# Staging of the item-feature blocks in the prologue: a new two-buffer layout, per-chunk load semaphores, and the placement of the pad clearing

A Trainium2 kernel in raw Bass, reviewed for correctness before it was run.

## The reference

~~~python
import numpy as np
import jax
import jax.numpy as jnp
def _softmax(x, axis=-1):
    return jax.nn.softmax(x, axis=axis)
def _gelu(x):
    return jax.nn.gelu(x, approximate=True)
def _silu(x):
    return jax.nn.silu(x)
def _sigmoid(x):
    return jax.nn.sigmoid(x)
def _layernorm(x, axis=-1, eps=1e-05):
    m = jnp.mean(x, axis=axis, keepdims=True)
    v = jnp.var(x, axis=axis, keepdims=True)
    return (x - m) / jnp.sqrt(v + eps)
def _scatter_add(tgt, idx, src, axis=0):
    return tgt.at[idx].add(src)
def _segment_sum(src, seg, n):
    return jax.ops.segment_sum(src, seg, n)
kernel_name = 'mk_adj_resnorm_d1_adj_r2_f43521'
def setup_inputs(seed: int=0):
    np.random.seed(seed)
    _w = jnp.asarray
    def _rec_inputs():
        import jax
        import jax.numpy as jnp
        _gk = jax.random.key(seed)
        x = -8.776e-05 + 1 * jax.random.normal(jax.random.fold_in(_gk, 1), (10000, 128), jnp.float32)
        _w = (1.0 + jnp.arange(10000, dtype=jnp.float32)) ** (-0.5)
        _w = _w / _w.mean()
        _pij = jnp.clip(0.0008 * _w[:, None] * _w[None, :], 0.0, 1.0)
        _a = jax.random.uniform(jax.random.fold_in(_gk, 2), (10000, 10000)) < _pij
        _a = jnp.logical_or(_a, jnp.eye(10000, dtype=bool))
        _af = _a.astype(jnp.float32)
        _af = _af * jax.random.uniform(jax.random.fold_in(_gk, 3), (10000, 10000), jnp.float32, 0.05, 1)
        adj = _af
        return (x, adj)
    x, adj = _rec_inputs()
    def _L0_gnn_setup():
        import jax, jax.numpy as jnp
        import numpy as np
        N_USER = 10000
        N_ITEM = 10000
        HID = 128
        key = jax.random.key(seed)
        k1, k2, k3, k4, k5, k6, k7 = jax.random.split(key, 7)
        scale = 1.0 / np.sqrt(HID)
        return {'user_feat': jax.random.normal(k1, (N_USER, HID), dtype=jnp.float32), 'item_feat': jax.random.normal(k2, (N_ITEM, HID), dtype=jnp.float32), 'adj': jax.random.uniform(k3, (N_USER, N_ITEM), dtype=jnp.float32), 'W_item': jax.random.uniform(k4, (HID, HID), dtype=jnp.float32, minval=-scale, maxval=scale), 'b_item': jax.random.uniform(k5, (HID,), dtype=jnp.float32, minval=-scale, maxval=scale), 'W_user': jax.random.uniform(k6, (HID, HID), dtype=jnp.float32, minval=-scale, maxval=scale), 'b_user': jax.random.uniform(k7, (HID,), dtype=jnp.float32, minval=-scale, maxval=scale)}
    _L0_gnn_all = _L0_gnn_setup()
    _L0_gnn_in = {k: v for k, v in _L0_gnn_all.items() if k in ('item_feat', 'W_item', 'b_item', 'W_user', 'b_user')}
    del _L0_gnn_all
    return {'x': x, 'adj': adj, 'L0_gnn_item_feat': _L0_gnn_in['item_feat'], 'L0_gnn_W_item': _L0_gnn_in['W_item'], 'L0_gnn_b_item': _L0_gnn_in['b_item'], 'L0_gnn_W_user': _L0_gnn_in['W_user'], 'L0_gnn_b_user': _L0_gnn_in['b_user']}
def reference(x, adj, L0_gnn_item_feat, L0_gnn_W_item, L0_gnn_b_item, L0_gnn_W_user, L0_gnn_b_user):
    import jax
    import jax.numpy as jnp
    def _L0_gnn_ref(user_feat, item_feat, adj, W_item, b_item, W_user, b_user):
        import jax, jax.numpy as jnp
        import numpy as np
        N_USER = 10000
        N_ITEM = 10000
        HID = 128
        h = item_feat @ W_item.T + b_item
        b = user_feat @ W_user.T + b_user
        return jax.nn.relu(adj @ h + b)
    x = _layernorm(x + _L0_gnn_ref(x, L0_gnn_item_feat, adj, L0_gnn_W_item, L0_gnn_b_item, L0_gnn_W_user, L0_gnn_b_user), axis=-1)
    return x
_drawn_inputs = setup_inputs
def setup_inputs(seed=0):
    import zlib
    import numpy as np
    out = dict(_drawn_inputs(seed))
    spreads = {}
    factors = {}
    for name, (base, spread) in spreads.items():
        noise = np.random.default_rng([zlib.crc32(name.encode()), seed]).standard_normal(out[name].shape)
        drawn = base * np.exp(spread * noise) if base else spread * noise
        out[name] = jnp.asarray(drawn.astype(out[name].dtype))
    for name, factor in factors.items():
        out[name] = (out[name] * factor).astype(out[name].dtype)
    return out
~~~

## The kernel before

This version passed the check below.

~~~python
from contextlib import ExitStack
import concourse.bass as bass
from concourse import mybir
FP32 = mybir.dt.float32
FP32R = mybir.dt.float32r
ALU = mybir.AluOpType
ACT = mybir.ActivationFunctionType
P = 128
SQ = 32
QUADS = P // SQ
N = 10000
D = 128
EPS = 1e-5
CHUNK_BLOCKS = [14, 14, 12, 14, 12, 12]
CHUNKS = len(CHUNK_BLOCKS)
CHUNK_AT = [sum(CHUNK_BLOCKS[:c]) for c in range(CHUNKS + 1)]
REST = N - CHUNK_AT[CHUNKS] * P
BLOCKS = CHUNK_AT[CHUNKS] + 1
RAW = 3
RAW_COLS = [448, 448, 416]
assert SQ * max(CHUNK_BLOCKS) == RAW_COLS[0]
assert SQ * (CHUNK_BLOCKS[CHUNKS - 1] + 1) == RAW_COLS[RAW - 1] and CHUNK_BLOCKS[2] == CHUNK_BLOCKS[5]
U = 2
UNITS = -(-BLOCKS // U)
WHOLE, SPLIT_G, SPLIT_V = range(3)
UNITS_G, UNITS_V = 23, 4
def kinds():
    pairs, others, out = UNITS - 1, 0, []
    every = (pairs - UNITS_G) // UNITS_V
    for u in range(pairs):
        if (u + 1) * UNITS_G // pairs > u * UNITS_G // pairs:
            out += [SPLIT_G] * U
        else:
            others += 1
            out += [SPLIT_V if others % every == 0 and others <= every * UNITS_V else WHOLE] * U
    return out + [WHOLE]
KIND = kinds()
IN_SBUF = [k for k in range(BLOCKS) if KIND[k] != SPLIT_V]
IN_PSUM = [k for k in range(BLOCKS) if KIND[k] == SPLIT_V]
SPLIT = [k for k in range(BLOCKS) if KIND[k] != WHOLE]
BY_G = [k for k in range(BLOCKS) if KIND[k] == SPLIT_G]
PLAIN = [k for k in range(BLOCKS) if KIND[k] == WHOLE]
T_SLOTS = 8
V_SLOTS = 4
S_SLOTS = 6
LAG = 5
FIRST = min(range(BLOCKS), key=lambda k: k + (LAG if k in SPLIT else -0.5))
LAST = max(range(BLOCKS), key=lambda k: k + (LAG if k in SPLIT else -0.5))
ROWS = 512
FULL = N // ROWS
NARROW = -(-(N - FULL * ROWS) // SQ) * SQ
NARROW_AT = N - NARROW
DOUBLE = FULL * ROWS - NARROW_AT
PAIRS = (FULL - 1) // 2
A_RELU, PE_TURN_OUT, V_RESIDUAL, V_STATS, V_VAR, A_ROOT, V_RSTD, V_NORM, A_STORE, A_STORED = \
    10, 11, 22, 23, 25, 29, 31, 32, 36, 42
PE_TURN_X, A_MOVE_X, PE_ADD_X = 50, 60, 66
SKEW = 44
def chunk_of(k):
    return next(c for c in range(CHUNKS) if k < CHUNK_AT[c + 1] or c == CHUNKS - 1)
def chunk_end(c):
    return BLOCKS if c == CHUNKS - 1 else CHUNK_AT[c + 1]
def seg_of(c):
    return SQ * CHUNK_BLOCKS[c] + (REST // QUADS if c == CHUNKS - 1 else 0)
def col_of(c, a):
    return CHUNK_AT[c] * P + a * seg_of(c)
def slot(among, slots, k):
    return among.index(k) % slots
def done(t, among, k):
    return len(among) * t + among.index(k) + 1
def before(t, among, slots, k):
    n = among.index(k) - slots
    if n >= 0:
        return t, among[n]
    return t - 1, [b for b in among if slot(among, slots, b) == slot(among, slots, k)][-1]
def segments(rows):
    return [(q, min(P, rows - q * P)) for q in range(-(-rows // P))]
def wait(eng, semaphore, count):
    if not isinstance(count, int) or count > 0:
        eng.wait_ge(semaphore, count)
def build(nc, x, adj, item, w_item, b_item, w_user, b_user, out):
    ctx = ExitStack()
    with ctx:
        def sb(name, shape, dtype=FP32):
            return ctx.enter_context(nc.sbuf_tensor(name, shape, dtype))
        def ps(name, shape):
            return ctx.enter_context(nc.psum_tensor(name, shape, FP32))
        def sem(name):
            return ctx.enter_context(nc.semaphore(name))
        h = sb("h", [P, len(PLAIN), D])
        h_hi = sb("h_hi", [P, len(SPLIT), D], FP32R)
        h_lo = sb("h_lo", [P, len(SPLIT), D], FP32R)
        raw = [sb(f"raw{i}", [P, ROWS // SQ, RAW_COLS[i]]) for i in range(RAW)]
        adjT = sb("adjT", [P, T_SLOTS, ROWS])
        adj_hi = sb("adj_hi", [P, S_SLOTS, ROWS], FP32R)
        adj_lo = sb("adj_lo", [P, S_SLOTS, ROWS], FP32R)
        ident = sb("ident", [P, P])
        w_raw = sb("w_raw", [P, 2, D])
        w_itemT = sb("w_itemT", [P, D])
        w_userT = sb("w_userT", [P, D])
        b_item_row = sb("b_item_row", [P, D])
        b_user_col = sb("b_user_col", [P, 1])
        eps_col = sb("eps_col", [P, 1])
        item_rest = sb("item_rest", [P, D])
        x_nat = sb("x_nat", [P, 2, ROWS // P, D])
        xT = sb("xT", [P, ROWS])
        act_out = sb("act_out", [P, ROWS])
        y = sb("y", [P, ROWS // P, D])
        stats = sb("stats", [P, ROWS // P, 6])
        mv = sb("mv", [P, ROWS // P, 2])
        std = sb("std", [P, ROWS // P])
        rstd = sb("rstd", [P, ROWS // P])
        o = sb("o", [P, 2, ROWS // P, D])
        item_stage = adjT[:, :, :].rearrange("p s (b d) -> p (s b) d", d=D)
        STAGE = T_SLOTS * ROWS // D // 2
        itemT = act_out[:, :].rearrange("p (s u d) -> p s u d", s=2, u=U)
        H_SLOTS = 2 * ROWS // D // U
        h_sum = o[:, :, :, :].rearrange("p g (s u) d -> p (g s) u d", u=U)
        acc = [ps(f"acc{i}", [P, ROWS]) for i in range(2)]
        adjT_ps = [ps(f"adjT_ps{i}", [P, ROWS]) for i in range(V_SLOTS)]
        ps_x = ps("ps_x", [P, ROWS])
        ps_o = ps("ps_o", [P, ROWS // P, D])
        ps_t = [adjT_ps[i][:, 0:U * D].rearrange("p (u d) -> p u d", u=U) for i in range(2)]
        ps_h = [adjT_ps[2 + i][:, 0:U * D].rearrange("p (u d) -> p u d", u=U) for i in range(2)]
        ident_zero = sem("ident_zero")
        ident_ready = sem("ident_ready")
        w_loaded = sem("w_loaded")
        bias_loaded = sem("bias_loaded")
        rest_zeroed = sem("rest_zeroed")
        item_loaded = [sem(f"item_loaded{i}") for i in range(2)]
        item_rest_loaded = sem("item_rest_loaded")
        w_turned = sem("w_turned")
        w_ready = sem("w_ready")
        item_turned = sem("item_turned")
        itemT_ready = sem("itemT_ready")
        h_product = sem("h_product")
        h_sum_ready = sem("h_sum_ready")
        h_hi_ready = sem("h_hi_ready")
        h_lo_ready = sem("h_lo_ready")
        consts_set = sem("consts_set")
        pad_zeroed = sem("pad_zeroed")
        raw_loaded = [sem(f"raw_loaded{i}") for i in range(RAW)]
        turned = sem("turned")
        hi_ready = sem("hi_ready")
        lo_ready_g = sem("lo_ready_g")
        lo_ready_v = sem("lo_ready_v")
        whole_used = sem("whole_used")
        split_used = sem("split_used")
        x_loaded = [sem(f"x_loaded{i}") for i in range(2)]
        x_turned = sem("x_turned")
        xT_ready = sem("xT_ready")
        x_done = sem("x_done")
        relu_done = sem("relu_done")
        out_turned = sem("out_turned")
        y_ready = sem("y_ready")
        stats_ready = sem("stats_ready")
        var_ready = sem("var_ready")
        std_ready = sem("std_ready")
        rstd_ready = sem("rstd_ready")
        o_ready = sem("o_ready")
        out_stored = [sem(f"out_stored{i}") for i in range(2)]
        block = ctx.enter_context(nc.Block())
        @block.sync
        def _(sp):
            def load_chunk(t, row0, rows, c):
                if c >= RAW:
                    wait(sp, turned, BLOCKS * t + chunk_end(c - RAW))
                else:
                    wait(sp, turned, BLOCKS * (t - 1) + chunk_end(c + RAW))
                for a in range(QUADS):
                    src = adj[bass.ds(row0, rows), col_of(c, a):col_of(c, a) + seg_of(c)]
                    sp.dma_start(raw[c % RAW][SQ * a:SQ * a + SQ, 0:rows // SQ, 0:seg_of(c)],
                                 src.rearrange("(r i) c -> i r c", i=SQ)).then_inc(raw_loaded[c % RAW], 16)
            def load_x(par, row0):
                sp.dma_start(x_nat[:, par, :, :],
                             x[bass.ds(row0, ROWS), :].rearrange("(q p) d -> p q d", p=P)
                             ).then_inc(x_loaded[par], 16)
            sp.wait_ge(item_loaded[0], 16 * QUADS)
            for c in range(RAW):
                sp.wait_ge(item_loaded[(c + 1) % 2], 16 * QUADS * ((c + 1) // 2 + 1))
                if c == RAW - 1:
                    sp.wait_ge(pad_zeroed, 1)
                load_chunk(0, 0, ROWS, c)
            load_x(0, 0)
            with sp.Fori(0, PAIRS) as i:
                for par in range(2):
                    t = 2 * i + par
                    for c in range(RAW, CHUNKS):
                        load_chunk(t, ROWS * t, ROWS, c)
                    for c in range(RAW):
                        load_chunk(t + 1, ROWS * t + ROWS, ROWS, c)
                    load_x(1 - par, ROWS * t + ROWS)
            for c in range(RAW, CHUNKS):
                load_chunk(FULL - 1, ROWS * (FULL - 1), ROWS, c)
            for c in range(RAW):
                load_chunk(FULL, NARROW_AT, NARROW, c)
            for q, rows in segments(NARROW):
                sp.dma_start(x_nat[0:rows, FULL % 2, q, :],
                             x[NARROW_AT + P * q:NARROW_AT + P * q + rows, :]).then_inc(x_loaded[FULL % 2], 16)
            for c in range(RAW, CHUNKS):
                load_chunk(FULL, NARROW_AT, NARROW, c)
        @block.gpsimd
        def _(pool):
            nc.gpsimd.memset(ident[:, :], 0.0).then_inc(ident_zero, 1)
            pool.wait_ge(ident_zero, 1)
            nc.gpsimd.affine_select(out=ident[:, :], in_=ident[:, :], compare_op=ALU.not_equal, fill=1.0,
                                    base=0, pattern=[[-1, P]], channel_multiplier=1).then_inc(ident_ready, 1)
            def blocks(t, k0, k1, rows=ROWS):
                for k in range(k0, k1):
                    if KIND[k] == SPLIT_G:
                        pool.wait_ge(hi_ready, done(t, SPLIT, k))
                        s = slot(SPLIT, S_SLOTS, k)
                        nc.gpsimd.tensor_tensor(adj_lo[:, s, 0:rows], adjT[:, slot(IN_SBUF, T_SLOTS, k), 0:rows],
                                                adj_hi[:, s, 0:rows].bitcast(FP32), ALU.subtract
                                                ).then_inc(lo_ready_g, 1)
            for n in range(len(SPLIT) // U):
                pool.wait_ge(h_hi_ready, n + 1)
                nc.gpsimd.tensor_tensor(h_lo[:, U * n:U * n + U, :], h_sum[:, n % H_SLOTS, :, :],
                                        h_hi[:, U * n:U * n + U, :].bitcast(FP32), ALU.subtract
                                        ).then_inc(h_lo_ready, 1)
            blocks(0, 0, SKEW)
            with pool.Fori(0, FULL - 1) as t:
                blocks(t, SKEW, BLOCKS)
                blocks(t + 1, 0, SKEW)
            blocks(FULL - 1, SKEW, BLOCKS)
            blocks(FULL, 0, BLOCKS, NARROW)
        @block.tensor
        def _(pe):
            def blocks(i, par, k0, k1, rows=ROWS, last_out=True):
                t = 2 * i + par
                for k in range(k0, k1):
                    if k == PE_TURN_OUT and last_out:
                        turn_out(t - 1, ROWS)
                    if k == PE_TURN_X:
                        pe.wait_ge(x_loaded[par], 16 * i + 16 * (1 if rows == ROWS else len(segments(rows))))
                        for q, n in segments(rows):
                            last = nc.tensor.transpose(ps_x[:, P * q:P * q + n], x_nat[0:n, par, q, :],
                                                       ident[0:n, 0:n])
                        last.then_inc(x_turned, 1)
                    if k == PE_ADD_X:
                        pe.wait_ge(xT_ready, t + 1)
                        nc.tensor.matmul(acc[par][:, 0:rows], w_userT[:, :], xT[:, 0:rows],
                                         start=False, stop=False).then_inc(x_done, 1)
                    if KIND[k] == WHOLE:
                        pe.wait_ge(turned, BLOCKS * t + k + 1)
                        nc.tensor.matmul(acc[par][:, 0:rows], h[:, PLAIN.index(k), :],
                                         adjT[:, slot(IN_SBUF, T_SLOTS, k), 0:rows],
                                         start=(k == FIRST), stop=(k == LAST)).then_inc(whole_used, 1)
                    if k >= LAG:
                        split_block(t, par, k - LAG, rows)
                    elif last_out:
                        split_block(t - 1, 1 - par, k - LAG + BLOCKS, ROWS)
            def split_block(t, par, k, rows):
                if KIND[k] == WHOLE:
                    return
                if KIND[k] == SPLIT_G:
                    pe.wait_ge(lo_ready_g, done(t, BY_G, k))
                else:
                    pe.wait_ge(lo_ready_v, done(t, IN_PSUM, k))
                n, s = SPLIT.index(k), slot(SPLIT, S_SLOTS, k)
                for part, (a, w) in enumerate(((adj_hi, h_hi), (adj_hi, h_lo), (adj_lo, h_hi))):
                    last = nc.tensor.matmul(acc[par][:, 0:rows], w[:, n, :], a[:, s, 0:rows],
                                            start=(k == FIRST and part == 0), stop=(k == LAST and part == 2))
                last.then_inc(split_used, 1)
            def turn_out(t, rows):
                pe.wait_ge(relu_done, t + 1)
                for q, n in segments(rows):
                    last = nc.tensor.transpose(ps_o[0:n, q, :], act_out[:, P * q:P * q + n], ident[:, :])
                last.then_inc(out_turned, 1)
            pe.wait_ge(ident_ready, 1)
            pe.wait_ge(w_loaded, 32)
            for n in range(2):
                last = nc.tensor.transpose(ps_t[1][:, n, :], w_raw[:, n, :], ident[:, :])
            last.then_inc(w_turned, 1)
            def turn_items(u):
                c = chunk_of(U * u)
                pe.wait_ge(item_loaded[c % 2], 16 * QUADS * (c // 2 + 1))
                if u == 1:
                    pe.wait_ge(w_ready, 1)
                wait(pe, itemT_ready, u - 1)
                for j, k in enumerate(range(U * u, min(U * u + U, BLOCKS))):
                    if k == BLOCKS - 1:
                        pe.wait_ge(item_rest_loaded, 16 * QUADS)
                        src = item_rest[:, :]
                    else:
                        src = item_stage[:, STAGE * (c % 2) + k - CHUNK_AT[c], :]
                    last = nc.tensor.transpose(ps_t[u % 2][:, j, :], src, ident[:, :])
                last.then_inc(item_turned, 1)
            turn_items(0)
            turn_items(1)
            for u in range(UNITS):
                pe.wait_ge(itemT_ready, u + 1)
                wait(pe, h_sum_ready, u - 1)
                for j, k in enumerate(range(U * u, min(U * u + U, BLOCKS))):
                    last = nc.tensor.matmul(ps_h[u % 2][:, j, :], itemT[:, u % 2, j, :], w_itemT[:, :],
                                            start=True, stop=True)
                last.then_inc(h_product, 1)
                if u + 2 < UNITS:
                    turn_items(u + 2)
            pe.wait_ge(h_lo_ready, len(SPLIT) // U)
            pe.wait_ge(h_sum_ready, UNITS)
            blocks(0, 0, 0, SKEW, last_out=False)
            with pe.Fori(0, PAIRS) as i:
                blocks(i, 0, SKEW, BLOCKS)
                blocks(i, 1, 0, SKEW)
                blocks(i, 1, SKEW, BLOCKS)
                blocks(i + 1, 0, 0, SKEW)
            blocks(PAIRS, 0, SKEW, BLOCKS)
            blocks(PAIRS, 1, 0, BLOCKS, NARROW)
            for k in range(BLOCKS - LAG, BLOCKS):
                split_block(FULL, 1, k, NARROW)
            turn_out(FULL, NARROW)
        @block.scalar
        def _(act):
            def blocks(i, par, k0, k1, rows=ROWS, last_out=True):
                t = 2 * i + par
                for k in range(k0, k1):
                    if last_out:
                        finish(k, i if par == 1 else i - 1, 1 - par)
                    if k == A_MOVE_X:
                        act.wait_ge(x_turned, t + 1)
                        nc.scalar.copy(xT[:, 0:rows], ps_x[:, 0:rows]).then_inc(xT_ready, 1)
                    if KIND[k] == WHOLE:
                        continue
                    act.wait_ge(turned, BLOCKS * t + k + 1)
                    bt, bk = before(t, SPLIT, S_SLOTS, k)
                    wait(act, split_used, done(bt, SPLIT, bk))
                    if KIND[k] == SPLIT_G:
                        src = adjT[:, slot(IN_SBUF, T_SLOTS, k), 0:rows]
                    else:
                        src = adjT_ps[slot(IN_PSUM, V_SLOTS, k)][:, 0:rows]
                    nc.scalar.copy(adj_hi[:, slot(SPLIT, S_SLOTS, k), 0:rows], src).then_inc(hi_ready, 1)
            def finish(k, i, par):
                t = 2 * i + par
                if k == A_RELU:
                    relu(t, par, ROWS)
                if k == A_ROOT:
                    root(t)
                if k == A_STORE:
                    act.wait_ge(o_ready, t + 1)
                    act.dma_start(out[bass.ds(ROWS * t, ROWS), :].rearrange("(q p) d -> p q d", p=P),
                                  o[:, par, :, :]).then_inc(out_stored[par], 16)
                if k == A_STORED:
                    act.wait_ge(out_stored[par], 16 * i + 16)
            def relu(t, par, rows):
                act.wait_ge(split_used, len(SPLIT) * (t + 1))
                act.wait_ge(whole_used, len(PLAIN) * (t + 1))
                act.wait_ge(x_done, t + 1)
                nc.scalar.activation(act_out[:, 0:rows], acc[par][:, 0:rows], ACT.Relu,
                                     bias=b_user_col[:, 0:1]).then_inc(relu_done, 1)
            def root(t):
                act.wait_ge(var_ready, t + 1)
                nc.scalar.activation(std[:, :], mv[:, :, 1], ACT.Sqrt, bias=eps_col[:, 0:1]
                                     ).then_inc(std_ready, 1)
            def load_items(c):
                if c >= 2:
                    act.wait_ge(item_turned, CHUNK_AT[c - 1] // U)
                n_blocks = CHUNK_BLOCKS[c]
                for a in range(QUADS):
                    rows = item[col_of(c, a):col_of(c, a) + SQ * n_blocks, :].rearrange("(b j) d -> j b d", j=SQ)
                    act.dma_start(item_stage[SQ * a:SQ * a + SQ, STAGE * (c % 2):STAGE * (c % 2) + n_blocks, :],
                                  rows).then_inc(item_loaded[c % 2], 16)
            act.dma_start(w_raw[:, 0, :], w_item).then_inc(w_loaded, 16)
            act.dma_start(w_raw[:, 1, :], w_user).then_inc(w_loaded, 16)
            load_items(0)
            act.dma_start(b_item_row[:, :], b_item.rearrange("(o d) -> o d", o=1).to_broadcast([P, D])
                          ).then_inc(bias_loaded, 16)
            act.dma_start(b_user_col[:, :], b_user.rearrange("(d o) -> d o", o=1)).then_inc(bias_loaded, 16)
            load_items(1)
            act.wait_ge(rest_zeroed, 1)
            for a in range(QUADS):
                first = col_of(CHUNKS - 1, a) + seg_of(CHUNKS - 1) - REST // QUADS
                act.dma_start(item_rest[SQ * a:SQ * a + REST // QUADS, :],
                              item[first:first + REST // QUADS, :]).then_inc(item_rest_loaded, 16)
            act.wait_ge(w_turned, 1)
            nc.scalar.copy(w_itemT[:, :], ps_t[1][:, 0, :])
            nc.scalar.copy(w_userT[:, :], ps_t[1][:, 1, :]).then_inc(w_ready, 1)
            for u in range(UNITS):
                for c in range(2, CHUNKS):
                    if U * u == CHUNK_AT[c - 1] + U:
                        load_items(c)
                if U * u in SPLIT:
                    n = SPLIT.index(U * u)
                    act.wait_ge(h_sum_ready, u + 1)
                    nc.scalar.copy(h_hi[:, n:n + U, :], h_sum[:, n // U % H_SLOTS, :, :]).then_inc(h_hi_ready, 1)
            act.wait_ge(bias_loaded, 32)
            act.wait_ge(consts_set, 1)
            blocks(0, 0, 0, SKEW, last_out=False)
            with act.Fori(0, PAIRS) as i:
                blocks(i, 0, SKEW, BLOCKS)
                blocks(i, 1, 0, SKEW)
                blocks(i, 1, SKEW, BLOCKS)
                blocks(i + 1, 0, 0, SKEW)
            blocks(PAIRS, 0, SKEW, BLOCKS)
            blocks(PAIRS, 1, 0, BLOCKS, NARROW)
            relu(FULL, 1, NARROW)
            root(FULL)
            act.wait_ge(o_ready, FULL + 1)
            for q, n in segments(NARROW):
                lo = DOUBLE if q == 0 else 0
                act.dma_start(out[NARROW_AT + P * q + lo:NARROW_AT + P * q + n, :], o[lo:n, 1, q, :]
                              ).then_inc(out_stored[1], 16)
            act.wait_ge(out_stored[0], 16 * (PAIRS + 1))
            act.wait_ge(out_stored[1], 16 * PAIRS + 16 * len(segments(NARROW)))
        @block.vector
        def _(dve):
            def blocks(i, par, k0, k1, rows=ROWS, last_out=True):
                t = 2 * i + par
                for k in range(k0, k1):
                    c = chunk_of(k)
                    if last_out:
                        finish(k, i if par == 1 else i - 1, 1 - par, ROWS)
                    if k == CHUNK_AT[c]:
                        fills = CHUNKS // RAW * t + c // RAW + 1
                        dve.wait_ge(raw_loaded[c % RAW], 16 * QUADS * fills)
                    if KIND[k] == SPLIT_V:
                        bt, bk = before(t, IN_PSUM, V_SLOTS, k)
                        wait(dve, lo_ready_v, done(bt, IN_PSUM, bk))
                        dst = adjT_ps[slot(IN_PSUM, V_SLOTS, k)][:, 0:rows]
                    else:
                        bt, bk = before(t, IN_SBUF, T_SLOTS, k)
                        if KIND[bk] == SPLIT_G:
                            wait(dve, lo_ready_g, done(bt, BY_G, bk))
                        else:
                            wait(dve, whole_used, done(bt, PLAIN, bk))
                        dst = adjT[:, slot(IN_SBUF, T_SLOTS, k), 0:rows]
                    if k == V_VAR and last_out:
                        dve.wait_ge(stats_ready, t)
                    b = k - CHUNK_AT[c]
                    nc.vector.transpose(dst.rearrange("p (r i) -> p r i", i=SQ),
                                        raw[c % RAW][:, 0:rows // SQ, SQ * b:SQ * b + SQ]).then_inc(turned, 1)
                    if k == V_VAR and last_out:
                        variance(ROWS)
                    if k >= 2 and KIND[k - 2] == SPLIT_V:
                        low(t, k - 2, rows)
            def low(t, k, rows):
                dve.wait_ge(hi_ready, done(t, SPLIT, k))
                s, v = slot(SPLIT, S_SLOTS, k), slot(IN_PSUM, V_SLOTS, k)
                nc.vector.tensor_tensor(adj_lo[:, s, 0:rows], adjT_ps[v][:, 0:rows],
                                        adj_hi[:, s, 0:rows].bitcast(FP32), ALU.subtract).then_inc(lo_ready_v, 1)
            def variance(rows):
                for q, n in segments(rows):
                    last = nc.vector.bn_aggr(mv[0:n, q, :], stats[0:n, q, :])
                last.then_inc(var_ready, 1)
            def finish(k, i, par, rows):
                t = 2 * i + par
                if k == V_RESIDUAL:
                    dve.wait_ge(out_turned, t + 1)
                    for q, n in segments(rows):
                        last = nc.vector.tensor_tensor(y[0:n, q, :], ps_o[0:n, q, :], x_nat[0:n, par, q, :], ALU.add)
                    last.then_inc(y_ready, 1)
                if k == V_STATS:
                    dve.wait_ge(y_ready, t + 1)
                    for q, n in segments(rows):
                        last = nc.vector.bn_stats(stats[0:n, q, :], y[0:n, q, :])
                    last.then_inc(stats_ready, 1)
                if k == V_RSTD:
                    dve.wait_ge(std_ready, t + 1)
                    nc.vector.reciprocal(rstd[:, :], std[:, :]).then_inc(rstd_ready, 1)
                if k == V_NORM:
                    dve.wait_ge(rstd_ready, t + 1)
                    for q, n in segments(rows):
                        last = nc.vector.tensor_scalar(o[0:n, par, q, :], y[0:n, q, :], mv[0:n, q, 0:1],
                                                       rstd[0:n, q:q + 1], ALU.subtract, ALU.mult)
                    last.then_inc(o_ready, 1)
            nc.vector.memset(item_rest[:, :], 0.0).then_inc(rest_zeroed, 1)
            nc.vector.memset(raw[RAW - 1][:, :, SQ * CHUNK_BLOCKS[RAW - 1]:], 0.0).then_inc(pad_zeroed, 1)
            nc.vector.memset(eps_col[:, :], EPS).then_inc(consts_set, 1)
            def move_items(u):
                n = min(U, BLOCKS - U * u)
                dve.wait_ge(item_turned, u + 1)
                wait(dve, h_product, u - 1)
                nc.vector.tensor_copy(itemT[:, u % 2, 0:n, :], ps_t[u % 2][:, 0:n, :]).then_inc(itemT_ready, 1)
            move_items(0)
            move_items(1)
            dve.wait_ge(bias_loaded, 32)
            for u in range(UNITS):
                n = min(U, BLOCKS - U * u)
                dve.wait_ge(h_product, u + 1)
                if U * u in SPLIT:
                    m = SPLIT.index(U * u) // U
                    wait(dve, h_lo_ready, m - H_SLOTS + 1)
                    dst = h_sum[:, m % H_SLOTS, :, :]
                else:
                    dst = h[:, PLAIN.index(U * u):PLAIN.index(U * u) + n, :]
                nc.vector.tensor_tensor(dst, ps_h[u % 2][:, 0:n, :],
                                        b_item_row[:, :].rearrange("p (o d) -> p o d", o=1).to_broadcast([P, n, D]),
                                        ALU.add).then_inc(h_sum_ready, 1)
                if u + 2 < UNITS:
                    move_items(u + 2)
            blocks(0, 0, 0, SKEW, last_out=False)
            with dve.Fori(0, PAIRS) as i:
                blocks(i, 0, SKEW, BLOCKS)
                blocks(i, 1, 0, SKEW)
                blocks(i, 1, SKEW, BLOCKS)
                blocks(i + 1, 0, 0, SKEW)
            blocks(PAIRS, 0, SKEW, BLOCKS)
            blocks(PAIRS, 1, 0, BLOCKS, NARROW)
            finish(V_RESIDUAL, PAIRS, 1, NARROW)
            finish(V_STATS, PAIRS, 1, NARROW)
            dve.wait_ge(stats_ready, FULL + 1)
            variance(NARROW)
            finish(V_RSTD, PAIRS, 1, NARROW)
            finish(V_NORM, PAIRS, 1, NARROW)
_INS = ["x", "adj", "L0_gnn_item_feat", "L0_gnn_W_item", "L0_gnn_b_item", "L0_gnn_W_user", "L0_gnn_b_user"]
def kernel(**inputs):
    import numpy as _np
    import concourse.bacc as _bacc
    from concourse import mybir as _mybir
    from concourse.bass_utils import run_bass_kernel_spmd as _run
    nc = _bacc.Bacc("TRN2", target_bir_lowering=False, num_devices=1)
    arrays, args = {}, []
    for name in _INS:
        a = _np.ascontiguousarray(inputs[name])
        arrays[f"in_{name}_dram"] = a
        args.append(nc.dram_tensor(f"in_{name}_dram", a.shape, _mybir.dt.from_np(a.dtype), kind="ExternalInput").ap())
    args.append(nc.dram_tensor("out_0_dram", (N, D), _mybir.dt.float32, kind="ExternalOutput").ap())
    build(nc, *args)
    return _run(nc, [arrays], core_ids=[0]).results[0]["out_0_dram"]
~~~

## The change

The prologue should load all 78 full item blocks without recycling a staging area. The first 52 blocks go into the third adjacency buffer, `raw[RAW - 1]`, which is idle until the main pass, and the other 26 go into `adjT`. Every item DMA can then be issued up front on the Activation queue, with one semaphore per chunk and no waits on PE progress. The zeroing of the pad columns in `raw[RAW - 1]` moves to after the last staged block there has been transposed, and it also releases the first adjacency load into that buffer.

~~~diff
--- before.py
+++ after.py
@@ -110,10 +110,13 @@
         mv = sb("mv", [P, ROWS // P, 2])
         std = sb("std", [P, ROWS // P])
         rstd = sb("rstd", [P, ROWS // P])
         o = sb("o", [P, 2, ROWS // P, D])
-        item_stage = adjT[:, :, :].rearrange("p s (b d) -> p (s b) d", d=D)
-        STAGE = T_SLOTS * ROWS // D // 2
+        stage = [raw[RAW - 1][:, :, :].rearrange("p r c -> p (r c)").rearrange("p (b d) -> p b d", d=D),
+                 adjT[:, :, :].rearrange("p s (b d) -> p (s b) d", d=D)]
+        STAGE = ROWS // SQ * RAW_COLS[RAW - 1] // D
+        assert BLOCKS - 1 - STAGE <= T_SLOTS * ROWS // D
+        STAGED_U = -(-STAGE // U)
         itemT = act_out[:, :].rearrange("p (s u d) -> p s u d", s=2, u=U)
         H_SLOTS = 2 * ROWS // D // U
         h_sum = o[:, :, :, :].rearrange("p g (s u) d -> p (g s) u d", u=U)
         acc = [ps(f"acc{i}", [P, ROWS]) for i in range(2)]
@@ -126,9 +129,9 @@
         ident_ready = sem("ident_ready")
         w_loaded = sem("w_loaded")
         bias_loaded = sem("bias_loaded")
         rest_zeroed = sem("rest_zeroed")
-        item_loaded = [sem(f"item_loaded{i}") for i in range(2)]
+        item_loaded = [sem(f"item_loaded{c}") for c in range(CHUNKS)]
         item_rest_loaded = sem("item_rest_loaded")
         w_turned = sem("w_turned")
         w_ready = sem("w_ready")
         item_turned = sem("item_turned")
@@ -158,8 +161,14 @@
         std_ready = sem("std_ready")
         rstd_ready = sem("rstd_ready")
         o_ready = sem("o_ready")
         out_stored = [sem(f"out_stored{i}") for i in range(2)]
+        def pieces(c):
+            lo, hi = CHUNK_AT[c], CHUNK_AT[c + 1]
+            mid = min(max(STAGE, lo), hi)
+            return [(s, b - s * STAGE, b - lo, n) for s, b, n in ((0, lo, mid - lo), (1, mid, hi - mid)) if n]
+        def loads_of(c):
+            return 16 * QUADS * len(pieces(c))
         block = ctx.enter_context(nc.Block())
         @block.sync
         def _(sp):
             def load_chunk(t, row0, rows, c):
@@ -174,11 +183,10 @@
             def load_x(par, row0):
                 sp.dma_start(x_nat[:, par, :, :],
                              x[bass.ds(row0, ROWS), :].rearrange("(q p) d -> p q d", p=P)
                              ).then_inc(x_loaded[par], 16)
-            sp.wait_ge(item_loaded[0], 16 * QUADS)
+            sp.wait_ge(item_loaded[CHUNKS - 2], loads_of(CHUNKS - 2))
             for c in range(RAW):
-                sp.wait_ge(item_loaded[(c + 1) % 2], 16 * QUADS * ((c + 1) // 2 + 1))
                 if c == RAW - 1:
                     sp.wait_ge(pad_zeroed, 1)
                 load_chunk(0, 0, ROWS, c)
             load_x(0, 0)
@@ -273,18 +281,18 @@
                 last = nc.tensor.transpose(ps_t[1][:, n, :], w_raw[:, n, :], ident[:, :])
             last.then_inc(w_turned, 1)
             def turn_items(u):
                 c = chunk_of(U * u)
-                pe.wait_ge(item_loaded[c % 2], 16 * QUADS * (c // 2 + 1))
+                pe.wait_ge(item_loaded[c], loads_of(c))
                 if u == 1:
                     pe.wait_ge(w_ready, 1)
                 wait(pe, itemT_ready, u - 1)
                 for j, k in enumerate(range(U * u, min(U * u + U, BLOCKS))):
                     if k == BLOCKS - 1:
                         pe.wait_ge(item_rest_loaded, 16 * QUADS)
                         src = item_rest[:, :]
                     else:
-                        src = item_stage[:, STAGE * (c % 2) + k - CHUNK_AT[c], :]
+                        src = stage[k // STAGE][:, k % STAGE, :]
                     last = nc.tensor.transpose(ps_t[u % 2][:, j, :], src, ident[:, :])
                 last.then_inc(item_turned, 1)
             turn_items(0)
             turn_items(1)
@@ -352,22 +360,22 @@
                 act.wait_ge(var_ready, t + 1)
                 nc.scalar.activation(std[:, :], mv[:, :, 1], ACT.Sqrt, bias=eps_col[:, 0:1]
                                      ).then_inc(std_ready, 1)
             def load_items(c):
-                if c >= 2:
-                    act.wait_ge(item_turned, CHUNK_AT[c - 1] // U)
-                n_blocks = CHUNK_BLOCKS[c]
-                for a in range(QUADS):
-                    rows = item[col_of(c, a):col_of(c, a) + SQ * n_blocks, :].rearrange("(b j) d -> j b d", j=SQ)
-                    act.dma_start(item_stage[SQ * a:SQ * a + SQ, STAGE * (c % 2):STAGE * (c % 2) + n_blocks, :],
-                                  rows).then_inc(item_loaded[c % 2], 16)
+                for s, at, b0, n in pieces(c):
+                    for a in range(QUADS):
+                        first = col_of(c, a) + SQ * b0
+                        act.dma_start(stage[s][SQ * a:SQ * a + SQ, at:at + n, :],
+                                      item[first:first + SQ * n, :].rearrange("(b j) d -> j b d", j=SQ)
+                                      ).then_inc(item_loaded[c], 16)
             act.dma_start(w_raw[:, 0, :], w_item).then_inc(w_loaded, 16)
             act.dma_start(w_raw[:, 1, :], w_user).then_inc(w_loaded, 16)
             load_items(0)
             act.dma_start(b_item_row[:, :], b_item.rearrange("(o d) -> o d", o=1).to_broadcast([P, D])
                           ).then_inc(bias_loaded, 16)
             act.dma_start(b_user_col[:, :], b_user.rearrange("(d o) -> d o", o=1)).then_inc(bias_loaded, 16)
-            load_items(1)
+            for c in range(1, CHUNKS):
+                load_items(c)
             act.wait_ge(rest_zeroed, 1)
             for a in range(QUADS):
                 first = col_of(CHUNKS - 1, a) + seg_of(CHUNKS - 1) - REST // QUADS
                 act.dma_start(item_rest[SQ * a:SQ * a + REST // QUADS, :],
@@ -375,11 +383,8 @@
             act.wait_ge(w_turned, 1)
             nc.scalar.copy(w_itemT[:, :], ps_t[1][:, 0, :])
             nc.scalar.copy(w_userT[:, :], ps_t[1][:, 1, :]).then_inc(w_ready, 1)
             for u in range(UNITS):
-                for c in range(2, CHUNKS):
-                    if U * u == CHUNK_AT[c - 1] + U:
-                        load_items(c)
                 if U * u in SPLIT:
                     n = SPLIT.index(U * u)
                     act.wait_ge(h_sum_ready, u + 1)
                     nc.scalar.copy(h_hi[:, n:n + U, :], h_sum[:, n // U % H_SLOTS, :, :]).then_inc(h_hi_ready, 1)
@@ -463,9 +468,8 @@
                         last = nc.vector.tensor_scalar(o[0:n, par, q, :], y[0:n, q, :], mv[0:n, q, 0:1],
                                                        rstd[0:n, q:q + 1], ALU.subtract, ALU.mult)
                     last.then_inc(o_ready, 1)
             nc.vector.memset(item_rest[:, :], 0.0).then_inc(rest_zeroed, 1)
-            nc.vector.memset(raw[RAW - 1][:, :, SQ * CHUNK_BLOCKS[RAW - 1]:], 0.0).then_inc(pad_zeroed, 1)
             nc.vector.memset(eps_col[:, :], EPS).then_inc(consts_set, 1)
             def move_items(u):
                 n = min(U, BLOCKS - U * u)
                 dve.wait_ge(item_turned, u + 1)
@@ -487,8 +491,10 @@
                                         b_item_row[:, :].rearrange("p (o d) -> p o d", o=1).to_broadcast([P, n, D]),
                                         ALU.add).then_inc(h_sum_ready, 1)
                 if u + 2 < UNITS:
                     move_items(u + 2)
+                if u + 3 == STAGED_U:
+                    nc.vector.memset(raw[RAW - 1][:, :, SQ * CHUNK_BLOCKS[RAW - 1]:], 0.0).then_inc(pad_zeroed, 1)
             blocks(0, 0, 0, SKEW, last_out=False)
             with dve.Fori(0, PAIRS) as i:
                 blocks(i, 0, SKEW, BLOCKS)
                 blocks(i, 1, 0, SKEW)
~~~

## The check

The check is the build for the chip, then a run in the instruction-level simulator with its race detector on. The run must end, and the outputs must be finite and agree with the reference within bounds. The ways it can end:

A. it passes
B. a data race: two accesses to the same memory (SBUF, PSUM or DRAM) that nothing orders, a PSUM bank conflict among them
C. a semaphore race: a wait that different increments can meet, or an increment or clear that is not ordered with a wait and can change what the wait sees
D. deadlock or hang: instructions wait on each other for ever, whether the build finds the cycle, the simulator stops, or the run times out
E. NaN or inf turns up in an output or on the way
F. wrong values: finite, but they differ from the reference by more than the check allows
G. a read of memory that was never written or still holds another tile's data, or an access out of bounds
H. the build refuses the kernel: no space, an operand or instruction that the hardware rules do not allow, or a check of the builder such as low-precision accumulation
I. the chip stops the program with an error

## The review, before the run

**Staging geometry.** `STAGE = ROWS // SQ * RAW_COLS[RAW - 1] // D` is 16·416/128 = 52, so the buffer is filled exactly. The remainder is 78 − 52 = 26 blocks, against 32 in `adjT`. `CHUNK_AT` is 0, 14, 28, 40, 54, 66, 78.

`pieces` gives one part for chunks 0, 1 and 2 at 0, 14 and 28. Chunk 3 gives (0, 40, 0, 12) and (1, 0, 12, 2). Chunks 4 and 5 give (1, 2, 0, 12) and (1, 14, 0, 12). The PE reads `stage[k // STAGE][:, k % STAGE, :]`, which is the same map. On the source side `first = col_of(c, a) + SQ * b0` is the old row range cut at a block boundary. The furthest row is 8448 + 3·388 + 384 = 9996, inside the 10000 rows. Both rearranges act on a contiguous row, and the DMA shapes match at [32, n, 128].

**`item_loaded[c]`.** Each chunk posts 64, and chunk 3 posts 128. The only waits are for the full `loads_of(c)`, so no partial sum can satisfy one. Chunk bounds are all even, so a two-block unit never spans two chunks. Block 78 comes from `item_rest` under its own semaphore.

**`raw[2]` as stage and then as adjacency buffer.** This reuse deserves the least trust. The item DMAs write it, PE transposes of units 0..25 read it, then the DVE memset writes columns 384:416 and the SP DMA writes 0:384.
- The memset sits under `if u + 3 == STAGED_U`, which is u = 23, after `move_items(25)` in program order.
- `move_items(25)` does `dve.wait_ge(item_turned, 26)`, so units 0..25, blocks 0..51, are all transposed. One unit earlier would have been a race; this is exact.
- SP executes `sp.wait_ge(pad_zeroed, 1)` before `load_chunk` for c = 2. The chain is item DMA, `item_loaded`, PE, `item_turned`, DVE, `pad_zeroed`, SP, so both the write-after-read and write-after-write hazards are covered.
- `raw[0]` and `raw[1]` are not staging areas, so loading them earlier is harmless.

**Stale items in the pad.** The memset covers all 16 row groups of columns 384:416. Chunk 2 writes 384 columns and chunk 5 writes 388, so 388:416 stays zero for block 78 in every pass. The DVE reads the pad only after `raw_loaded[2]`, which follows `pad_zeroed`.

**`adjT` as stage.** The item DMAs are its first writers. The DVE overwrites it only in `blocks(0, ...)`, after `move_items(39)` has waited for `item_turned` of 40. That covers every read and, through the PE waits, every item DMA.

**Deadlock.** ACT issues all item loads with no wait. Its next wait, `rest_zeroed`, is met by the first DVE instruction. SP waits on `item_loaded[4]`, which depends only on ACT's DMAs. `pad_zeroed` depends on prologue work alone, and nothing before u = 23 waits for an adjacency load. u = 23 lies within `range(UNITS)` (40 units), so the memset is emitted exactly once.

**Implicit ordering lost with the old ACT waits.** ACT no longer waits on `item_turned`. Its remaining accesses have their own guards, among them `w_turned` for the `ps_t[1]` copies, `h_sum_ready` for `h_hi`, and `split_used`, `whole_used` and `x_done` for `act_out`. The `h_sum` reuse still rests on `h_lo_ready`.

**PSUM.** The `ps_t` and `ps_h` hand-offs (`itemT_ready`, `h_sum_ready`) are untouched and use separate banks.

**Space and numerics.** No tensor is added, and there are only four extra semaphores. The arithmetic is identical, with the same rows on the same partitions.

**Residual doubt.** About 36 DMAs may be outstanding on the Activation queue, where there were about 16. Each has at most 32·14 runs, far below the 65,535-per-engine limit in the Trainium skill's DMA page.

A 93%, B 2%, C 1%, D 1%, E 0.5%, F 1%, G 0.5%, H 0.8%, I 0.2%.

Forecast: A

## The result

The version passed the check.

## Which parts matter

Each of these was run through the same check:

- the change without its part at lines 178 to 277 (from `sp.wait_ge(item_loaded[0], 16 * QUADS)`) of the kernel before: deadlocked ("DeadlockException: Deadlock detected! / simulate(): machine quiescent with 29 timeline(s) still parked — deadlock: /   core 0 I-2725: parked on SemWait { wait: SyncWait { sync_type: semaphore, id: 117, ant_name: Some("h_sum_ready"), wait_mode: sem_ge_imm, wait_value: Some(14), wait_reg: None }, receive_overhead_ns: 8 }")
- the change without its part at lines 467 to 491 (from `nc.vector.memset(raw[RAW - 1][:, :, SQ * CHUNK_BLOCKS[RAW - 1]:], 0.0)`) of the kernel before: failed with a data race ("RaceCondition: Single-core race (core 0) / WRITE(raw2) without proper synchronization with prior op WRITE(raw2) which is DVE instruction #2, but this WRITE is only synchronized with DVE instructions through #0. The current op is SDMA packets on HWDGE queue of Activation (qActDynamicHW) engines 0,1,2,3,4,5,6,7,8,9,10,11,12,13,14,15 (#2 on engine 0). / Prior Instruction I-3940 : DVE Memset out=[dt.float32@raw2_set+384:[[6656, 128], [416, 16], [1, 32]]] mode=Const constant=0  update:S[pad_zeroed]++1")

## Why

The riskiest place is `raw[RAW - 1]`, which now stages 16·416/128 = 52 item blocks before it holds adjacency data. Its last staged unit is 25 (blocks 50 and 51). The memset runs under `if u + 3 == STAGED_U`, so u = 23, just after `move_items(25)`. That call executes `dve.wait_ge(item_turned, u + 1)` with the value 26, so every block staged in this buffer has been transposed.

The PE had itself waited on `item_loaded[c]` for chunks 0 to 3, so every item DMA into this buffer had landed too. SP comes next, through `sp.wait_ge(pad_zeroed, 1)` ahead of its c = 2 load. That unchanged line now also protects the staged items.

The run without the part at lines 467 to 491 decides that the move was needed. With the memset left at the start of the DVE program, the detector found an Activation-queue DMA write of `raw2` unordered with the memset, "only synchronized with DVE instructions through #0". ACT issues these loads without waiting for that memset.

Ordering alone would not have rescued the early place. The staged items fill all 6656 columns of a partition, including 384:416 of each row group. Chunk 2 writes only columns 0:384 and chunk 5 only 0:388. Items would therefore remain in 388:416, and block 78 multiplies those columns by rows of `h` that hold `b_item`, because `item_rest` is zero there. Wrong sums would be expected (not run).

The exact unit matters as well. Block 51 occupies columns 6528 to 6655, and the memset of row group 15 touches columns 6624 to 6655. A memset placed before `move_items(25)` would have had only units 0 to 24 confirmed, so it could erase part of block 51 before the PE read it (not run).

The second risk is the count of loads. Each chunk has its own semaphore. It reaches 64, or 128 for chunk 3, whose blocks straddle the two buffers. The waits ask for exactly `loads_of(c)`. Had chunk 3's wait asked for 64, any mixture of its eight DMAs could have met it (not run).

The run without the part at lines 178 to 277 shows the old waits failing against the new semaphores. The PE's old wait for chunk 2 asks `item_loaded[0]` for 128, and that semaphore now stops at 64. The sequence in code order is as follows:
- The PE issues product 12, then enters `turn_items(14)` and parks at that wait.
- The DVE adds unit 12, making `h_sum_ready` 13, then parks in `move_items(14)` on `item_turned` of 15.
- ACT reaches u = 13, a split unit, and waits for `h_sum_ready` of 14. This is the printed wait.

SP's old wait before its c = 1 load asks for the same unreachable 128. That run removed the edits to the SP and PE waits together, so it does not separate them.

`adjT` stages the other 26 blocks. Its first overwrite is in `blocks(0, ...)` on the DVE, after `move_items(39)` has waited for `item_turned` of 40. The old ACT waits on `item_turned` could go because no staging slot is reused for items any more.

No run tests whether the new `sp.wait_ge(item_loaded[CHUNKS - 2], ...)` is needed. By the code it guards no buffer: `raw[0]` and `raw[1]` are not staged in, and `raw[2]` is held by `pad_zeroed`.

## On a chip

A simulator pass does not show how a chip handles the 36 DMAs that ACT can now issue in the prologue before its first wait on the PE, for `w_turned`. The Trainium skill's DMA page gives a limit of 65,535 descriptors per engine for one DMA, which these loads stay far below. Nothing shown says whether this many outstanding DMAs on one queue matter.

## The review in hindsight

The forecast was right. The deciding step was "The memset sits under `if u + 3 == STAGED_U`, which is u = 23, after `move_items(25)` in program order", followed to `item_turned` of 26 and on to `pad_zeroed`. The run with the memset left in its old place raced on the same buffer. The review's check of `item_loaded` counts was the other half, and the run with the old waits deadlocked there.

One remark is loose. "`raw[0]` and `raw[1]` are not staging areas, so loading them earlier is harmless" assumes that these loads move earlier. Against the item loads they move later: the first adjacency load used to follow chunks 0 and 1, and now follows chunk 4. Against the PE the `raw[1]` load can come earlier, because the chunk 2 load it used to follow waited for `item_turned` of 7. The conclusion stands because the two buffers share nothing with the items.

## What to carry to other kernels

When a buffer gains a second use in a prologue, list everything that already writes it, constant fills included, and check how each is ordered against every write and read of the new use; a fill whose values are needed later must come after them. The fill left in its old place here raced with the new DMAs. When one semaphore is split into several, recompute every wait on every engine, since an old cumulative count can become unreachable and stop engines several steps away.
